# A change to a kernel

A Trainium2 kernel in raw Bass. Each change is traced through the code before it is run; then its result is given, and at the end why.

## The inputs

The reference program's inputs, by name, type and shape:

~~~text
x: float32 [2, 2048, 512]
cond_1024: float32 [2, 512]
L0_cond_Wx: float32 [512, 512]
L0_cond_Wh: float32 [512, 512]
L0_cond_b: float32 [512]
L0_ffn_w1: float32 [2048, 512]
L0_ffn_b1: float32 [2048]
L0_ffn_w2: float32 [512, 2048]
L0_ffn_b2: float32 [512]
~~~

## The kernel

This version passes the check below. Parts that the changes do not touch are left out, as marked.

~~~python
from contextlib import ExitStack
import concourse.bass as bass
from concourse import mybir
ALU = mybir.AluOpType
ACT = mybir.ActivationFunctionType
F32 = mybir.dt.float32
BF16 = mybir.dt.bfloat16
F16 = mybir.dt.float16
U16 = mybir.dt.uint16
I16 = mybir.dt.int16
I32 = mybir.dt.int32
AX_X = mybir.AxisListType.X
AX_XY = mybir.AxisListType.XY
AX_XYZ = mybir.AxisListType.XYZ
P = 128
BATCH, T, D, F = 2, 2048, 512, 2048
KT = D // P
FT = F // P
COLS = P
CHUNKS = COLS // BATCH
STEPS = T // CHUNKS
# ... lines 22 to 27 left out
WH_SCALE = 256.0
SEAM_TOL = 2.0 ** -17
GTOK = 512
NTOK = BATCH * T
GROUPS = NTOK // GTOK
# ... lines 33 to 36 left out
HALF = GTOK // 2
# ... lines 38 to 44 left out
KEPT, SPILL = 4, 3
LAST = 4
HELD = (8, 9, 10, 11)
PLACE = {0: 0, 1: 1, 2: 2, 3: 3, 5: 0, 6: 1, 7: 2}
SPILLED = (5, 6, 7)
TURNS = (1, 5, 6, 7, 3, 0, 2, LAST)
TOKENS = (5, 3, 6, 4, 7, 0, 1, 2)
def tokens(g):
    return TOKENS[g]
STORED_AT = {1: 1, 5: 0, 6: 3, 7: 0, 3: 3, 0: 0, 2: 2}
Q_SLOT = {6: 5, 7: 4, 3: 0, 0: 1, 2: 2, LAST: 6}
AHEAD = 2
assert GROUPS == KEPT + SPILL + 1
QUARTERS = 4
# ... lines 59 to 64 stand in the diff
BESIDE_FIX = {4: (0, 3), 5: (3, 6), 6: (6, 9), 7: (9, 12), 8: (12, 15), 9: (15, 18),
              10: (18, 20), 11: (20, 23), 12: (23, 26)}
def holder_of(i):
    before = [e for e in range(i) if FIRST_BANK[e] == FIRST_BANK[i]]
    return before[-1] if before else None
# ... lines 70 to 72 left out
LATE = HELD[0]
SCALED_PAIRS = (GROUPS - 1) * PAIRS + LATE // 2
EPS = 1e-8
ROUND = 1.5 * 2.0 ** 23
ACT_MAX = 255.0
# ... lines 78 to 80 left out
HQ_RING = 8
OWN = (0, 4, 8, 12)
Y_RING = KT
# ... lines 84 to 89 left out
def rnn_ffn_program(nc, xT, h0T, wx, wh, bT, w1, b1T, w2, b2T, ident, yT):
    with ExitStack() as ctx:
        def sb(name, shape, dt):
            return ctx.enter_context(nc.sbuf_tensor(name, shape, dt))
        def sem(name):
            return ctx.enter_context(nc.semaphore(name))
# ... lines 96 to 98 left out
        def part(at, words, dtype=F32):
            area = arena[:, at:at + words]
            return area if dtype == F32 else area.bitcast(dtype)
# ... lines 102 to 127 left out
        keep_words = FT * GTOK
        keep_at = xw_words + D - keep_words
        assert keep_at + KEPT * keep_words == work + keep_words
        keep_flat = part(keep_at, KEPT * keep_words)
        keep = keep_flat.rearrange("p (g f t) -> p g f t", g=KEPT, f=FT)
        rings = work + keep_words
        hidden = part(rings, HQ_RING * GTOK // 2, U16).rearrange("p (r t) -> p r t", r=HQ_RING)
        hq = part(rings, HQ_RING * GTOK // 2, F16).rearrange("p (r t) -> p r t", r=HQ_RING)
        q_second_ints = part(rings, KT * GTOK // 2, U16).rearrange("p (k t) -> p k t", k=KT)
        q_second = part(rings, KT * GTOK // 2, F16).rearrange("p (k t) -> p k t", k=KT)
        first_at = xw_words + D
        assert first_at == keep_at + STORED_AT[TURNS[0]] * keep_words
        q_first_ints = part(first_at, KT * GTOK // 2, U16).rearrange("p (k t) -> p k t", k=KT)
        q_first = part(first_at, KT * GTOK // 2, F16).rearrange("p (k t) -> p k t", k=KT)
        u_own = part(rings + HQ_RING * GTOK // 2, GTOK, I16).rearrange(
# ... lines 143 to 149 stand in the diff
        w1_words = sb("w1_words", [P, KT * F // 2], F32)
        w1t = w1_words[:, :].bitcast(F16).rearrange("p (k f) -> p k f", k=KT)
        wx_sums = w1_words[:, 0:4 * 2 * HALF].rearrange("p (i k n) -> p i k n", i=4, k=2)
        w2t = sb("w2t", [P, FT, D], F16)
        w1_ints = w2t
        x_done = x_in[:, X_ORDER[2]:X_ORDER[2] + 2]
# ... lines 156 to 161 stand in the diff
            return last_keep[:, last_at(f):last_at(f) + 2, :]
        spill = nc.dram_tensor("spill", (SPILL, P, keep_words), F32, kind="Internal").ap()
        id32 = sb("id32", [P, P], F32)
        ones = sb("ones", [1, P], F32)
        b_sb = sb("b_sb", [P, KT], F32)
# ... lines 167 to 187 left out
        s_hid_inv = sb("s_hid_inv", [P, 1], F32)
# ... lines 189 to 195 left out
        scale1 = sb("scale1", [P, FT], F32)
        bias1 = sb("bias1", [P, FT], F32)
        s2 = sb("s2", [P, KT], F32)
        s2_inv = sb("s2_inv", [P, KT], F32)
        s2_bits = sb("s2_bits", [P, KT], F32)
        bq2 = sb("bq2", [P, KT], F32)
        t2 = sb("t2", [P, KT], F32)
        bank = ctx.enter_context(nc.psum_tensor("bank", [P, 8, 512], F32))
# ... lines 204 to 273 left out
        spilled = [sem(f"spilled{n}") for n in range(QUARTERS)]
        fetched = [sem(f"fetched{n}") for n in range(QUARTERS)]
# ... lines 276 to 278 left out
        hid_spread = sem("hid_spread")
        sums_scale_ready = sem("sums_scale_ready")
        scales1_ready = sem("scales1_ready")
        scales2_ready = sem("scales2_ready")
# ... lines 283 to 288 stand in the diff
        y_ready = sem("y_ready")
        xb_landed = [sem(f"xb_landed{k}") for k in range(KT)]
        xb_begun = sem("xb_begun")
        xb_ready = sem("xb_ready")
        y_stored = [sem(f"y_stored{k}") for k in range(KT)]
        xT_v = xT.rearrange("(k p) (g t) -> g p k t", p=P, t=GTOK)
        yT_v = yT.rearrange("(k p) (g t) -> g k p t", p=P, t=GTOK)
        xTk_v = xT.rearrange("(k p) (g t) -> g k p t", p=P, t=GTOK)
        w1_v = w1.rearrange("(i a p) d -> i p a d", a=4, p=P)
# ... lines 298 to 300 left out
        def while_flagged(engine, flag, repair, then):
            with engine.If(flag != 0):
                with engine.Fori(1, CHUNKS) as r:
# ... lines 304 to 323 left out
        block = ctx.enter_context(nc.Block())
        @block.sync
        def _(sp):
# ... lines 327 to 331 left out
            def load_x(i, par, first=False):
                if not first:
                    sp.wait_ge(x_landed[par], (i - 2) * 8 if par == 0 else (i - 1) * 8)
                nc.sync.dma_start(x_in[:, X_ORDER[i]], xT_v[X_ORDER[i]]).then_inc(x_landed[par], 16)
            def load_w(g, par, piece):
                sp.wait_ge(w_in_free, g + 1)
                nc.sync.dma_start(*piece).then_inc(w_landed[par], 16)
# ... lines 339 to 355 left out
            sp.wait_ge(product[3], GROUPS - 1)
            sp.wait_ge(w_in_free, 2 + KT)
            for n in range(FT):
                nc.sync.dma_start_transpose(w1t[:, :, n * P:(n + 1) * P],
                                            w1_ints[:, n, :]).then_inc(w1_turned, 16)
            sp.wait_ge(w1_turned, 16 * FT)
            sp.wait_ge(w_in_free, 2 + 2 * KT)
            for i in range(KT):
                nc.sync.dma_start_transpose(w2t[:, :, i * P:(i + 1) * P],
                                            w2_ints[:, i, :]).then_inc(w2_turned, 16)
            piece = keep_words // QUARTERS
            per = PAIRS // QUARTERS
            for s, g in enumerate(SPILLED):
                for n in range(QUARTERS):
                    sp.wait_ge(acc_kept, ACC_RING + TURNS.index(g) * PAIRS + (n + 1) * per)
                    if s > 0:
                        sp.wait_ge(spilled[n], 16 * s)
# ... lines 373 to 406 stand in the diff
        def _(pool):
            nc.gpsimd.dma_start(states[:, 0, :, 0:BATCH], h0T).then_inc(h0_in, 16)
            nc.gpsimd.dma_start(b1_sb[:, :], b1T).then_inc(b12_in, 16)
            nc.gpsimd.dma_start(b2_sb[:, :], b2T).then_inc(b12_in, 16)
            nc.gpsimd.memset(ones[:, :], 1.0).then_inc(ones_set, 1)
            nc.gpsimd.memset(ones_col[:, :], 1.0).then_inc(ones_set, 1)
            def x_sums(i):
# ... lines 414 to 416 left out
                elif i > 2:
# ... lines 418 to 420 left out
                done = 4 * (i - 1)
                nc.gpsimd.tensor_tensor(x_sum(i, 1), x_part(i, 0, 1), x_part(i, 0, 0),
                                        ALU.subtract).then_inc(x_sums_ready, 1)
                pool.wait_ge(x_sums_ready, done + 1)
                nc.gpsimd.tensor_tensor(x_sum(i, 3), x_part(i, 1, 1), x_part(i, 0, 1),
                                        ALU.subtract).then_inc(x_sums_ready, 1)
                nc.gpsimd.tensor_tensor(x_sum(i, 2), x_part(i, 1, 1), x_sum(i, 1),
                                        ALU.subtract).then_inc(x_sums_ready, 1)
                pool.wait_ge(x_sums_ready, done + 3)
                nc.gpsimd.tensor_tensor(x_sum(i, 4), x_part(i, 1, 0), x_sum(i, 2),
                                        ALU.subtract).then_inc(x_sums_ready, 1)
# ... lines 432 to 442 stand in the diff
            pe.sem_inc(acc_kept, ACC_RING)
            pe.sem_inc(hq_used, HQ_RING)
            pe.sem_inc(y_ready, Y_RING)
            pe.sem_inc(y_half, 1)
            def idle_products(n, at, weights, source):
                for _ in range(n):
                    nc.tensor.matmul(bank[:, at, :], weights, source, start=True, stop=True)
            pe.wait_ge(idle_set, 1)
            idle_products(IDLE_START, 7, idle_in[:, 0:P], idle_in)
            def half_product(n, at, weights, x_half, first=False):
                for k in range(2):
                    for j in range(2):
                        mm = nc.tensor.matmul(bank[:, at, j * HALF:(j + 1) * HALF],
                                              weights[:, k, j * P:(j + 1) * P], x_half[:, k, :],
                                              start=(first and j == 0 and k == 0), stop=(k == 1),
                                              skip_group_check=True)
# ... lines 459 to 470 left out
            def guess_step(s):
                n = s - (STEPS - GUESS)
                pe.wait_ge(guess_laid, n)
                for j in range(KT):
                    for k in range(KT):
                        if j == 0 and k % 2 == 0:
                            pe.wait_ge(guess_ready, 2 * (n - 1) + k // 2 + 1)
                        mm = nc.tensor.matmul(guess_bank(s, j), wh_high[:, k, j * P:(j + 1) * P],
                                              guess[:, (n - 1) % 2, k, 0:SEAM], start=False,
                                              stop=(k == KT - 1), skip_group_check=True)
                    if j % 2 == 1:
                        mm.then_inc(guess_z, 1)
            def products(n, at, state):
# ... lines 484 to 488 left out
                for j in range(KT):
                    for k in range(2, KT):
                        if j == 0:
                            pe.wait_ge(state_ready, n * KT + k + 1)
                        mm = nc.tensor.matmul(bank[:, at + j, 0:COLS],
                                              wh_sb[:, k, j * P:(j + 1) * P], state(k),
                                              start=False, stop=(k == KT - 1))
                    mm.then_inc(z_ready, 1)
# ... lines 497 to 504 left out
            def fix_step(t):
                def add(j, k):
# ... lines 507 to 517 left out
                for j, k in ((0, 2), (0, 3), (1, 2), (1, 3)):
                    mm = add(j, k)
                mm.then_inc(fixed_z, 1)
                for j, k in ((2, 1), (2, 2), (2, 3), (3, 1), (3, 2), (3, 3)):
                    mm = add(j, k)
                mm.then_inc(fixed_z, 1)
            for k in range(KT):
                pe.wait_ge(wx_in[k], 16)
                pe.wait_ge(x0_in[k], 16)
                for j in range(KT):
                    mm = nc.tensor.matmul(bank[:, j, :], wx_sb[:, k, j * P:(j + 1) * P],
                                          x_in[:, X_ORDER[0], k, :], start=(k == 0),
                                          stop=(k == KT - 1))
                    if k == KT - 1:
                        mm.then_inc(xw_acc, 1)
# ... lines 533 to 598 left out
            def turn_stat(n, at):
                pe.wait_ge(stat_ready, n + 1)
                nc.tensor.transpose(bank[0:1, at, 0:P], stat[:, :], id32[:, :]).then_inc(stat_turned, 1)
            def spread_guess():
                pe.wait_ge(row_ready, 1)
                nc.tensor.matmul(bank[:, SCALE_BANK, 0:1], ones[:, :], guess_row[:, :], start=True,
                                 stop=True).then_inc(stat_spread, 1)
            def count_seams(n, width):
                pe.wait_ge(seams_judged, n + 1)
                nc.tensor.matmul(bank[0:1, COUNT_BANK, 0:width], ones_col[:, :], seam_over[:, 0:width],
                                 start=True, stop=True).then_inc(seams_counted, 1)
            pe.wait_ge(wh_in, 16)
            pe.wait_ge(h0_in, 16)
            pe.wait_ge(small_in, 32)
            pe.wait_ge(ones_set, 2)
            pe.wait_ge(state_ready, KT)
# ... lines 615 to 621 stand in the diff
            bits.then_inc(fix_bits_set, 1)
            def first_product(f, k, states_in, at):
                return nc.tensor.matmul(bank[:, at, :], w1t[:, k, f * P:(f + 1) * P],
                                        states_in[:, k, :], start=(k == 0), stop=(k == KT - 1))
            def unchecked_product(n, made):
                i, k = n // KT, n % KT
                mm = first_product(first_tile(i), k, q_first, FIRST_BANK[i])
                if i % 2 == 1 and k == KT - 1:
                    mm.then_inc(made, 1)
# ... lines 631 to 659 left out
            def first_pair(states_in, pair, made, last=False):
                for f in (2 * pair, 2 * pair + 1):
                    for k in range(KT):
                        mm = first_product(f, k, states_in, f % 8)
                    if last and f == FT - 2:
                        mm.then_inc(half_ready, 1)
                mm.then_inc(made, 1)
            def first_products(turn, states_in, last=False):
                for pair in range(PAIRS):
                    pe.wait_ge(acc_kept, turn * PAIRS + pair + 1)
# ... lines 670 to 678 left out
            def repair(r):
                pe.wait_ge(acc_kept, ACC_RING + PAIRS)
                pe.wait_ge(seams_moved, r)
                pe.sem_inc(repair_begun, 1)
# ... lines 683 to 686 left out
                pe.sem_inc(flag_seen, 1)
            def first_again():
# ... lines 689 to 696 left out
                pe.wait_ge(kept_again, PAIRS)
# ... lines 698 to 701 left out
            for pair in range(SECOND_UNCHECKED, PAIRS):
# ... lines 703 to 706 left out
                else:
                    pe.wait_ge(acc_kept, PAIRS + pair + 1)
# ... lines 709 to 722 left out
            nc.tensor.transpose(bank[0:1, HIDDEN_BANK, 0:P], s_hid[:, :], id32[:, :]).then_inc(
# ... lines 724 to 731 left out
            def second_product(g, f, d):
                return nc.tensor.matmul(bank[:, 4 + d, :], w2t[:, f, d * P:(d + 1) * P],
                                        hq[:, f % HQ_RING, :], start=(f == 0), stop=(f == FT - 1))
            def wait_hidden(g, f):
                first = f - f % 2
                mine = sum(o < first for o in OWN)
                if first in OWN:
                    pe.wait_ge(own_ready, g * len(OWN) + mine + 1)
                else:
                    pe.wait_ge(relu_ready, g * (PAIRS - len(OWN)) + first // 2 - mine + 1)
            def opening_products(g):
                for f in range(2):
# ... lines 744 to 750 stand in the diff
                    second_product(g, f, KT - 1).then_inc(hq_used, 1)
            def last_products(g):
                for d in range(KT):
                    for f in range(FT - TOGETHER, FT):
                        if d == 0:
                            wait_hidden(g, f)
                        mm = second_product(g, f, d)
                        if d == KT - 1:
                            mm.then_inc(hq_used, 1)
                    if d < KT - 1:
                        mm.then_inc(y_acc, 1)
            def second_products(g):
                opening_products(g)
                for f in range(2, FT - TOGETHER):
                    wait_hidden(g, f)
                    for d in range(KT):
# ... lines 767 to 774 stand in the diff
            for k in range(KT):
                nc.scalar.dma_start(x_in[:, X_ORDER[0], k, :], x0_v[k]).then_inc(x0_in[k], 16)
            act.wait_ge(small_in, 32)
            def keep_direct(j):
                act.wait_ge(xw_acc, j + 1)
                first = X_ORDER[0] * SLOTS_PER_GROUP
                nc.scalar.activation(xw[:, first:first + SLOTS_PER_GROUP, j, :],
                                     bank[:, j, :].rearrange("p (s c) -> p s c", c=COLS),
                                     ACT.Identity, bias=b_sb[:, j:j + 1]).then_inc(xw_kept, 1)
            def keep_half(i, r, t, kept):
                out = xw_part(i, r, t)
                for j in range(2):
                    nc.scalar.activation(
                        out[:, :, j, :], bank[:, chain_bank(i), j * HALF:(j + 1) * HALF].rearrange(
                            "p (s c) -> p s c", c=COLS),
                        ACT.Identity, bias=b_sb[:, 2 * r + j:2 * r + j + 1]).then_inc(kept, 1)
# ... lines 791 to 809 left out
            def lay_guess(s):
# ... lines 811 to 819 left out
                src = xw[:, s].rearrange("p (a k) c -> p a k c", a=2)
                nc.scalar.activation(laid[:, :, :, 0:SEAM], src[:, :, :, 0:SEAM], ACT.Identity,
                                     scale=WH_SCALE).then_inc(guess_laid, 1)
            def guess_tanh(s):
                n = s - (STEPS - GUESS)
                for a in range(2):
                    act.wait_ge(guess_z, 2 * (n - 1) + a + 1)
                    if s < STEPS - 1:
                        nc.scalar.activation(guess[:, n % 2, 2 * a:2 * a + 2, 0:SEAM],
                                             guess_pair(s, a), ACT.Tanh,
                                             scale=1.0 / WH_SCALE).then_inc(guess_ready, 1)
                        continue
                    for j in range(2 * a, 2 * a + 2):
                        nc.scalar.activation(states[:, 0, j, BATCH:COLS], guess_pair(s, a)[:, j % 2],
                                             ACT.Tanh, scale=1.0 / WH_SCALE).then_inc(state_ready, 1)
# ... lines 835 to 889 left out
            def lay_fixed(t):
# ... lines 891 to 894 left out
                nc.scalar.activation(laid, fixed[:, t - 1].rearrange("p (a k) c -> p a k c", a=2),
                                     ACT.Identity, scale=WH_SCALE).then_inc(fixed_laid, 1)
            def fix_tanh(t):
                for a in range(2):
                    at = 4 + 2 * (t % 2) + a
                    act.wait_ge(fixed_z, 2 * (t - 1) + a + 1)
                    nc.scalar.activation(fixed[:, t - 1, 2 * a:2 * a + 2, :],
                                         bank[:, at, 0:2 * COLS].rearrange("p (k c) -> p k c", k=2),
                                         ACT.Tanh,
                                         scale=1.0 / WH_SCALE).then_inc(fixed_ready, 1)
            def keep_tile(out, f, at, cols=slice(0, GTOK)):
                return nc.scalar.activation(out[:, cols], bank[:, at, cols], ACT.Identity,
                                            bias=bq1[:, f:f + 1], scale=s1_bits[:, f:f + 1])
# ... lines 908 to 924 left out
            def first_pairs_kept(first, end):
                for pair in range(first, end):
                    act.wait_ge(acc_ready, pair + 1)
                    if first_tile(2 * pair + 1) == FIXED - 1:
                        act.wait_ge(error_ready, 2 * FIXED + 2)
                    keep_first(2 * pair).then_inc(first_kept, 1)
                    keep_first(2 * pair + 1).then_inc(acc_kept, 1)
            for t in range(1, FIXED + 1):
# ... lines 933 to 939 left out
                elif t == 8:
                    keep_first(0, slice(HALF, GTOK)).then_inc(first_kept, 1)
                elif t == 9:
                    keep_first(1, slice(0, HALF))
                elif t == 10:
                    keep_first(1, slice(HALF, GTOK)).then_inc(acc_kept, 1)
# ... lines 946 to 951 left out
            def repair(r):
# ... lines 953 to 957 left out
                act.sem_inc(flag_seen, 1)
            def kept_once_more():
                act.wait_ge(scales_again, 1)
                for pair in range(PAIRS):
                    act.wait_ge(made_again, pair + 1)
                    keep_first(2 * pair)
                    keep_first(2 * pair + 1).then_inc(kept_again, 1)
                act.wait_ge(made_again, PAIRS + SECOND_UNCHECKED)
# ... lines 966 to 972 left out
            for turn, g in enumerate(TURNS[:-1]):
# ... lines 974 to 980 left out
                if turn == 2:
                    act.wait_ge(q_ready, KT + SPILL)
                for pair in range(PAIRS):
                    act.wait_ge(acc_ready, turn * PAIRS + pair + 1)
                    if turn >= 2:
                        act.wait_ge(kept_seen, (turn - 2) * PAIRS + pair + 1)
                    if staged and pair % (PAIRS // QUARTERS) == 0:
                        act.wait_ge(spilled[pair * QUARTERS // PAIRS], (staged[-1] + 1) * 16)
                    f = 2 * pair
                    keep_pair(keep[:, at, f:f + 2, :], f)
            for pair in range(PAIRS):
                f = 2 * pair
                if f not in HELD:
                    act.wait_ge(acc_ready, (GROUPS - 1) * PAIRS + pair + 1)
                    if f > HELD[-1]:
                        act.wait_ge(acc_seen, pair - HELD[0] // 2 + 1)
# ... lines 997 to 1035 stand in the diff
                ins.then_inc(link, 1)
                dve.wait_ge(link, value)
            nc.vector.memset(idle_in, 0.0).then_inc(idle_set, 1)
            nc.vector.memset(seam_over[:, 3:4], 0.0)
            dve.sem_inc(w_in_free, 2)
            W_LINKS = 6
            def begin_integers(g, scales, inverses, absmax, first, n):
                par = g % 2
                dve.wait_ge(w_landed[par], g * 8 + (16 - 8 * par))
                src = w_in[:, par, :].rearrange("p (a d) -> p a d", a=n)
                cols = slice(first, first + n)
                linked(nc.vector.tensor_reduce(absmax[:, cols], src, AX_X, ALU.max,
# ... lines 1048 to 1052 left out
                for a in range(n):
                    last = nc.vector.tensor_scalar(src[:, a, :], src[:, a, :],
# ... lines 1055 to 1057 left out
            def end_integers(g, ints):
# ... lines 1059 to 1063 left out
                dve.sem_inc(w_in_free, 1)
# ... lines 1065 to 1069 left out
            def end(g):
# ... lines 1071 to 1080 left out
            nc.vector.tensor_tensor(wx_sums[:, 2], wx_part(0, 0), wx_part(0, 1),
                                    ALU.subtract).then_inc(wx_sums_ready, 1)
            nc.vector.tensor_tensor(wx_sums[:, 3], wx_part(1, 0), wx_sums[:, 1],
                                    ALU.subtract).then_inc(wx_sums_ready, 1)
# ... lines 1085 to 1091 left out
            def add_part(i, at, r, t, added):
                kept = xw_part(i, r, t).rearrange("p s j c -> p j s c")
                nc.vector.tensor_tensor(kept, bank[:, at, :].rearrange("p (j s c) -> p j s c", j=2,
                                                                       c=COLS),
                                        kept, ALU.add).then_inc(added, 1)
# ... lines 1097 to 1208 left out
            def check_seams(r):
                base = (r - 1) * SEAM_LINKS + 3
                done = (r + 1) * (STEPS * KT) + KT
# ... lines 1212 to 1242 left out
            def quantise(turn, ints, ready):
                states_of = group_states(TURNS[turn])
                for k in range(KT):
                    last = nc.vector.tensor_scalar(ints[:, k].rearrange("p (s c) -> p s c", c=COLS),
# ... lines 1247 to 1306 left out
            for a, slot in ((0, FIXED), (1, STEPS)):
                last = nc.vector.tensor_reduce(slot_max[:, slot:slot + 1],
# ... lines 1309 to 1322 left out
            def repair(r):
# ... lines 1324 to 1326 left out
                dve.sem_inc(repair_begun, 1)
# ... lines 1328 to 1333 left out
                dve.sem_inc(flag_seen, 1)
            def scaled_again():
# ... lines 1336 to 1339 left out
                dve.sem_inc(row_known, 1)
                dve.wait_ge(acc_ready, PAIRS + SECOND_UNCHECKED)
                dve.wait_ge(acc_kept, ACC_RING + PAIRS)
# ... lines 1343 to 1352 left out
                dve.sem_inc(scales_again, 1)
                dve.wait_ge(kept_again, PAIRS)
# ... lines 1355 to 1358 left out
            for turn, g in enumerate(TURNS):
                if turn + AHEAD < GROUPS:
                    quantise_ahead(turn + AHEAD)
                for pair in range(LATE // 2 if g == LAST else PAIRS):
                    f = first_tile(2 * pair) if turn == 0 else 2 * pair
                    dve.wait_ge(acc_kept, ACC_RING + turn * PAIRS + pair + 1)
                    source = last_pair(f) if g == LAST else keep[:, STORED_AT[g], f:f + 2, :]
# ... lines 1366 to 1368 left out
            for f, width in ((LATE, 2), (LATE + 2, 2), (LATE + 4, 2), (LATE + 6, 1), (LATE + 7, 1)):
                if f == FT - 2:
                    dve.wait_ge(half_ready, 1)
                else:
                    dve.wait_ge(acc_ready, (GROUPS - 1) * PAIRS + f // 2 + 1)
                last = nc.vector.tensor_reduce(late_max[:, f - LATE:f - LATE + width],
                                               bank[:, f % 8:f % 8 + width, :], AX_X, ALU.max)
                if f != FT - 2:
                    last.then_inc(acc_seen, 1)
            dve.wait_ge(kept_seen, SCALED_PAIRS)
            dve.wait_ge(acc_seen, PAIRS - HELD[0] // 2)
            chain(nc.vector.tensor_tensor(late_max[:, :], late_max[:, :], s1_bits[:, LATE:FT],
                                          ALU.mult))
            chain(nc.vector.tensor_tensor(hid_parts[:, SCALED_PAIRS:], late_max[:, :],
                                          bq1[:, LATE:FT], ALU.add))
            nc.vector.tensor_reduce(s_hid[:, :], hid_parts[:, :], AX_X, ALU.max).then_inc(hid_ready, 1)
            dve.wait_ge(hid_turned, 1)
            nc.vector.tensor_reduce(stat_row[:, 0:1], bank[0:1, HIDDEN_BANK, 0:P], AX_X,
                                    ALU.max).then_inc(hid_row, 1)
            dve.wait_ge(hid_spread, 1)
# ... lines 1389 to 1437 stand in the diff
            bias_steps(chain, b2_sb, s2_inv, t2)
            quantised_bias(chain, bq2, b2_sb, s2, t2)
# ... lines 1440 to 1454 stand in the diff
    from concourse.bass_utils import run_bass_kernel_spmd
    def steps_first(a):
        a = np.asarray(a).reshape(BATCH, CHUNKS, STEPS, D)
        return np.ascontiguousarray(a.transpose(3, 2, 1, 0).reshape(D, NTOK))
    def by_partition(a, tiles):
        return np.ascontiguousarray(np.asarray(a).reshape(tiles, P).T)
# ... lines 1461 to 1481 left out
~~~

## The check

Each version is built for the chip and then run in the instruction-level simulator with its race detector on. The run must end, and the outputs must be finite and agree with the reference within bounds. A version can fail by a data race, a semaphore race, a deadlock, NaN or inf, wrong values, a read of memory that it has not written, or a refusal by the build. The simulator fills memory that was never written with NaN and refuses most reads of bytes that still belong to an earlier tile.

## Change 1, to the kernel above

~~~diff
--- before.py
+++ after.py
@@ -59,6 +59,12 @@
 PAIRS = FT // 2
 LAST_TURN = GROUPS - 1
 SECOND_UNCHECKED = 2
+ORDER = (LAST, 3, 0, 5, 1, 6, 2, 7)
+BY_QUARTERS = (2, 4, 6)
+PLAIN = (0, 1, 3, 5, 7)
+HALF_F = FT // 2
+CHAIN_BANK, PLAIN_BANK, OTHER_BANK = 0, 1, 2
+TAKEN = 5
 FIRST_BANK = (0, 1, 2, 3, 0, 1, 6, 4, 5, 2, 3, 0, 1, 6, 4, 5)
 SCALE_ROW_BANK, SCALE_BANK = 0, 1
 ROW_BANK, COUNT_BANK = 7, 7
@@ -143,7 +149,28 @@
             "p (r t) -> p r t", r=2)
         last_tiles = FT - len(HELD)
         last_keep = part(0, last_tiles * GTOK).rearrange("p (f t) -> p f t", f=last_tiles)
-        xb = part(last_tiles * GTOK, KT * GTOK).rearrange("p (k t) -> p k t", k=KT)
+        xb_pair = [part(at, KT * GTOK).rearrange("p (k t) -> p k t", k=KT)
+                   for at in (last_tiles * GTOK, 0)]
+        def xb(n):
+            return xb_pair[n % 2]
+        quarter_words = keep_words // QUARTERS
+        assert KT * GTOK == quarter_words and last_tiles * GTOK == 3 * quarter_words
+        places = ([quarter_words, 2 * quarter_words]
+                  + [keep_at + 3 * keep_words + n * quarter_words for n in range(QUARTERS)]
+                  + [keep_at + n * quarter_words for n in range(QUARTERS)]
+                  + [keep_at + keep_words + n * quarter_words for n in range(2)])
+        def fetched_pair(g, f):
+            at = places[SPILLED.index(g) * QUARTERS + f // QUARTERS] + f % QUARTERS * GTOK
+            return part(at, 2 * GTOK).rearrange("p (e t) -> p e t", e=2)
+        def whole_ints(g, pair):
+            return part(keep_at + g * keep_words + pair * GTOK, GTOK, U16).rearrange(
+                "p (e t) -> p e t", e=2)
+        def whole_part(g, c, t):
+            half = part(keep_at + g * keep_words + c * HALF_F * GTOK // 2, HALF_F * GTOK // 2, F16)
+            return half.rearrange("p (f t u) -> p f t u", f=HALF_F, t=2)[:, :, t, :]
+        def whole_sum(g, m):
+            at = keep_at + g * keep_words + keep_words // 2 + (m - 1) * HALF_F * HALF // 2
+            return part(at, HALF_F * HALF // 2, F16).rearrange("p (f u) -> p f u", f=HALF_F)
         y_scaled = part((last_tiles + KT) * GTOK, GTOK)
         assert (last_tiles + KT + 1) * GTOK <= keep_at
         assert Q_SLOT[LAST] * KT * GTOK // 2 >= last_tiles * GTOK
@@ -156,6 +183,13 @@
         assert X_ORDER[3] == X_ORDER[2] + 1
         w2_ints = x_done.bitcast(F16).rearrange("p g k t -> p (g k t)").rearrange(
             "p (i f) -> p i f", i=KT)
+        w2_words = HALF_F * HALF // 2
+        assert 4 * w2_words == KT * F // 2
+        def w2_part(c, r):
+            return w2t[:, c * HALF_F:(c + 1) * HALF_F, r * HALF:(r + 1) * HALF]
+        def w2_sum(m):
+            area = w1_words[:, m * w2_words:(m + 1) * w2_words].bitcast(F16)
+            return area.rearrange("p (f n) -> p f n", f=HALF_F)
         def last_at(f):
             return f if f < HELD[0] else f - len(HELD)
         def last_pair(f):
@@ -283,6 +317,11 @@
         relu_ready = sem("relu_ready")
         own_rounded = sem("own_rounded")
         own_ready = sem("own_ready")
+        whole_made = sem("whole_made")
+        whole_sums = sem("whole_sums")
+        w2_sums = sem("w2_sums")
+        quarter_made = sem("quarter_made")
+        quarter_taken = sem("quarter_taken")
         hq_used = sem("hq_used")
         y_acc = sem("y_acc")
         y_half = sem("y_half")
@@ -373,34 +412,45 @@
                     at = STORED_AT[g] * keep_words + n * piece
                     nc.sync.dma_start(spill[s, :, n * piece:(n + 1) * piece],
                                       keep_flat[:, at:at + piece]).then_inc(spilled[n], 16)
-            def fetch(s, quarters):
-                sp.wait_ge(relu_ready, (s + 1) * (PAIRS - len(OWN)))
-                sp.wait_ge(own_ready, (s + 1) * len(OWN))
-                for n in quarters:
-                    sp.wait_ge(spilled[n], 16 * SPILL)
-                    if s > 0:
-                        sp.wait_ge(fetched[n], 16 * s)
-                    at = PLACE[SPILLED[s]] * keep_words + n * piece
-                    nc.sync.dma_start(keep_flat[:, at:at + piece],
-                                      spill[s, :, n * piece:(n + 1) * piece]).then_inc(fetched[n], 16)
-            def store(g):
+            def fetch(k):
+                s, n = k // QUARTERS, k % QUARTERS
+                if k < 2:
+                    sp.wait_ge(relu_ready, PAIRS - len(OWN))
+                    sp.wait_ge(own_ready, len(OWN))
+                elif k < 2 + QUARTERS:
+                    sp.wait_ge(relu_ready, 2 * (PAIRS - len(OWN)))
+                    sp.wait_ge(own_ready, 2 * len(OWN))
+                else:
+                    sp.wait_ge(quarter_made, 7 if k < 2 + 2 * QUARTERS else 14)
+                sp.wait_ge(spilled[n], 16 * SPILL)
+                if s > 0:
+                    sp.wait_ge(fetched[n], 16 * s)
+                nc.sync.dma_start(part(places[k], quarter_words),
+                                  spill[s, :, n * piece:(n + 1) * piece]).then_inc(fetched[n], 16)
+            def store(n):
                 for d in range(KT):
-                    sp.wait_ge(y_ready, Y_RING + g * KT + d + 1)
-                    nc.sync.dma_start(yT_v[tokens(g), d], xb[:, d]).then_inc(y_stored[d], 16)
-            def load_again(g):
+                    sp.wait_ge(y_ready, Y_RING + n * KT + d + 1)
+                    nc.sync.dma_start(yT_v[tokens(ORDER[n]), d], xb(n)[:, d]).then_inc(y_stored[d], 16)
+            def load_again(n):
                 for d in range(KT):
-                    sp.wait_ge(y_stored[d], g * 16)
-                    nc.sync.dma_start(xb[:, d], xTk_v[tokens(g), d]).then_inc(xb_landed[d], 16)
+                    if n > 1:
+                        sp.wait_ge(y_stored[d], (n - 1) * 16)
+                    nc.sync.dma_start(xb(n)[:, d], xTk_v[tokens(ORDER[n]), d]).then_inc(xb_landed[d], 16)
             sp.wait_ge(acc_ready, GROUPS * PAIRS)
-            for d in range(KT):
-                nc.sync.dma_start(xb[:, d], xTk_v[tokens(0), d]).then_inc(xb_landed[d], 16)
-            for g in range(2 * SPILL):
-                store(g)
-                load_again(g + 1)
-                fetch(g // 2, (0, 1) if g % 2 == 0 else (2, 3))
-            store(GROUPS - 2)
-            load_again(GROUPS - 1)
-            store(GROUPS - 1)
+            load_again(0)
+            sp.wait_ge(relu_ready, 1)
+            sp.wait_ge(own_ready, 1)
+            load_again(1)
+            fetches = {0: (0, 1), 1: (2, 3, 4), 2: (5, 6, 7), 3: (8, 9), 4: (10, 11)}
+            for n in range(GROUPS):
+                if n == 0:
+                    for k in fetches[0]:
+                        fetch(k)
+                store(n)
+                if n + 2 < GROUPS:
+                    load_again(n + 2)
+                for k in fetches.get(n, ()) if n > 0 else ():
+                    fetch(k)
             for d in range(KT):
                 sp.wait_ge(y_stored[d], 16 * GROUPS)
         @block.gpsimd
@@ -432,11 +482,10 @@
             for i in range(1, GROUPS):
                 x_sums(i)
             pool.wait_ge(scales2_ready, 1)
-            with pool.Fori(0, GROUPS) as g:
+            for n in range(GROUPS):
                 for d in range(KT):
-                    pool.wait_ge(xb_landed[d], g * 16 + 16)
-                    pool.sem_inc(xb_begun, 1)
-                    nc.gpsimd.tensor_scalar(xb[:, d], xb[:, d], bq2[:, d:d + 1], None,
+                    pool.wait_ge(xb_landed[d], n * 16 + 16)
+                    nc.gpsimd.tensor_scalar(xb(n)[:, d], xb(n)[:, d], bq2[:, d:d + 1], None,
                                             ALU.add).then_inc(xb_ready, 1)
         @block.tensor
         def _(pe):
@@ -615,7 +664,7 @@
             main_pass(0)
             pe.wait_ge(w2_turned, 16 * KT)
             def keep_going(n, at=IDLE_BANK):
-                idle_products(n, at, w1t[:, 0, 0:P], w1t[:, 0, 0:GTOK])
+                idle_products(n, at, w2t[:, 0, 0:P], w2t[:, 0, 0:GTOK])
             for at in range(4, 8):
                 bits = nc.tensor.matmul(bank[:, at, 0:2 * COLS], w1t[:, 0, 0:P],
                                         w1t[:, 0, 0:2 * COLS], start=True, stop=True)
@@ -744,7 +793,8 @@
                     wait_hidden(g, f)
                     for d in range(KT - 1):
                         if f == 0:
-                            pe.wait_ge(y_ready, g * KT + d + 1)
+                            if g > 0:
+                                pe.wait_ge(y_ready, Y_RING + PLAIN[g - 1] * KT + d + 1)
                         second_product(g, f, d)
                 pe.wait_ge(y_half, g + 1)
                 for f in range(2):
@@ -767,8 +817,39 @@
                         mm = second_product(g, f, d)
                     mm.then_inc(hq_used, 1)
                 last_products(g)
-            with pe.Fori(0, GROUPS) as g:
-                second_products(g)
+            def quarter_product(at, weights, hidden_quarter, first=False):
+                for f in range(HALF_F):
+                    for j in range(2):
+                        mm = nc.tensor.matmul(bank[:, at, j * HALF:(j + 1) * HALF],
+                                              weights[:, f, j * P:(j + 1) * P], hidden_quarter[:, f, :],
+                                              start=(first and f == 0 and j == 0),
+                                              stop=(f == HALF_F - 1), skip_group_check=True)
+                mm.then_inc(quarter_made, 1)
+            def products_by_quarters(i):
+                g = ORDER[BY_QUARTERS[i]]
+                pe.wait_ge(whole_made, (i + 1) * PAIRS)
+                if i > 0:
+                    pe.wait_ge(y_ready, Y_RING + (BY_QUARTERS[i - 1] + 1) * KT)
+                quarter_product(CHAIN_BANK, w2_part(0, 0), whole_part(g, 0, 0), first=True)
+                quarter_product(PLAIN_BANK, w2_part(1, 0), whole_part(g, 1, 0), first=True)
+                pe.wait_ge(w2_sums, 2)
+                pe.wait_ge(whole_sums, 4 * i + 3)
+                pe.wait_ge(quarter_taken, TAKEN * i + 1)
+                quarter_product(CHAIN_BANK, w2_sum(1), whole_sum(g, 2))
+                quarter_product(OTHER_BANK, w2_sum(0), whole_sum(g, 1), first=True)
+                pe.wait_ge(w2_sums, 4)
+                pe.wait_ge(quarter_taken, TAKEN * i + 3)
+                quarter_product(CHAIN_BANK, w2_sum(2), whole_sum(g, 3))
+                pe.wait_ge(quarter_taken, TAKEN * i + 4)
+                quarter_product(OTHER_BANK, w2_sum(3), whole_part(g, 1, 1))
+                pe.wait_ge(whole_sums, 4 * i + 4)
+                pe.wait_ge(quarter_taken, TAKEN * i + 5)
+                quarter_product(CHAIN_BANK, w2_part(1, 1), whole_sum(g, 4))
+            for n in range(GROUPS):
+                if n in BY_QUARTERS:
+                    products_by_quarters(BY_QUARTERS.index(n))
+                else:
+                    second_products(PLAIN.index(n))
         @block.scalar
         def _(act):
             x0_v = xTk_v[X_ORDER[0]]
@@ -997,39 +1078,63 @@
                     keep_pair(last_keep[:, last_at(f):last_at(f) + 2, :], f,
                               first_kept=spare_kept if f % 8 == SPARE_BANK and f > HELD[-1] else None)
             act.wait_ge(scales1_ready, 1)
-            def relus(g, source, fetches=None, first=False):
-                for f in range(0, FT, 2):
-                    if f == 4 and not first:
-                        scale_output(g - 1)
-                    if f in OWN:
-                        continue
-                    if fetches is not None:
-                        act.wait_ge(fetched[f * QUARTERS // FT], fetches * 16)
-                    act.wait_ge(hq_used, g * FT + f + 2)
-                    if source is None and f in HELD:
-                        for e in range(2):
-                            made = nc.scalar.activation(
-                                hidden[:, (f + e) % HQ_RING, :], bank[:, (f + e) % 8, :], ACT.Relu,
-                                bias=bias1[:, f + e:f + e + 1], scale=scale1[:, f + e:f + e + 1])
-                    else:
-                        src = last_pair(f) if source is None else source(f)
-                        made = nc.scalar.activation(hidden[:, f % HQ_RING:f % HQ_RING + 2, :], src,
-                                                    ACT.Relu, scale=s_hid_inv[:, 0:1])
-                    made.then_inc(relu_ready, 1)
-            def scale_output(g):
+            def hidden_source(g, f):
+                if g == LAST:
+                    return last_pair(f)
+                return fetched_pair(g, f) if g in SPILLED else keep[:, g, f:f + 2, :]
+            def ring_pair(i, f):
+                g = ORDER[PLAIN[i]]
+                if g in SPILLED:
+                    act.wait_ge(fetched[f // QUARTERS], (SPILLED.index(g) + 1) * 16)
+                act.wait_ge(hq_used, i * FT + f + 2)
+                if g == LAST and f in HELD:
+                    for e in range(2):
+                        made = nc.scalar.activation(
+                            hidden[:, (f + e) % HQ_RING, :], bank[:, (f + e) % 8, :], ACT.Relu,
+                            bias=bias1[:, f + e:f + e + 1], scale=scale1[:, f + e:f + e + 1])
+                else:
+                    made = nc.scalar.activation(hidden[:, f % HQ_RING:f % HQ_RING + 2, :],
+                                                hidden_source(g, f), ACT.Relu,
+                                                scale=s_hid_inv[:, 0:1])
+                made.then_inc(relu_ready, 1)
+            def whole_pairs(i, first, end):
+                g = ORDER[BY_QUARTERS[i]]
+                for pair in range(first, end):
+                    if pair > 0:
+                        act.wait_ge(whole_made, i * PAIRS + pair)
+                    nc.scalar.activation(whole_ints(g, pair), keep[:, g, 2 * pair:2 * pair + 2, :],
+                                         ACT.Relu, scale=s_hid_inv[:, 0:1]).then_inc(whole_made, 1)
+            def scale_output(i):
                 d = KT - 1
-                act.wait_ge(hq_used, HQ_RING + g * FT + FT)
-                act.wait_ge(y_ready, Y_RING + g * KT)
+                act.wait_ge(hq_used, HQ_RING + i * FT + FT)
+                act.wait_ge(y_ready, Y_RING + PLAIN[i] * KT)
                 nc.scalar.mul(y_scaled[:, :], bank[:, 4 + d, :],
                               s2_bits[:, d:d + 1]).then_inc(y_half, 1)
-            relus(0, lambda f: keep[:, 0, f:f + 2, :], first=True)
+            ring_pair(0, 2)
+            ring_pair(0, 6)
+            whole_pairs(0, 0, 2)
             act.wait_ge(scales2_ready, 1)
-            with act.Fori(1, LAST) as g:
-                relus(g, lambda f: keep[:, g, f:f + 2, :])
-            relus(LAST, None)
-            with act.Fori(SPILLED[0], GROUPS) as g:
-                relus(g, lambda f: keep[:, g - SPILLED[0], f:f + 2, :],
-                      fetches=g - (SPILLED[0] - 1))
+            ring_pair(0, 10)
+            whole_pairs(0, 2, 4)
+            ring_pair(0, 14)
+            whole_pairs(0, 4, 6)
+            ring_pair(1, 2)
+            scale_output(0)
+            ring_pair(1, 6)
+            whole_pairs(0, 6, 8)
+            ring_pair(1, 10)
+            ring_pair(1, 14)
+            for i in range(len(BY_QUARTERS)):
+                ring_pair(i + 2, 2)
+                scale_output(i + 1)
+                ring_pair(i + 2, 6)
+                if i + 1 < len(BY_QUARTERS):
+                    whole_pairs(i + 1, 0, 6)
+                    ring_pair(i + 2, 10)
+                    whole_pairs(i + 1, 6, 8)
+                else:
+                    ring_pair(i + 2, 10)
+                ring_pair(i + 2, 14)
         @block.vector
         def _(dve):
             def linked(ins, link, value):
@@ -1389,49 +1494,77 @@
             chain(nc.vector.tensor_scalar(s_hid[:, :], bank[:, HIDDEN_BANK, P:P + 1], EPS,
                                           1.0 / ACT_MAX, ALU.max, ALU.mult))
             linked(nc.vector.reciprocal(s_hid_inv[:, :], s_hid[:, :]), scales1_ready, 1)
-            def output(g, tiles, last=False):
+            def output(i, tiles, last=False):
+                n = PLAIN[i]
                 for d in tiles:
-                    dve.wait_ge(xb_ready, g * KT + d + 1)
+                    dve.wait_ge(xb_ready, n * KT + d + 1)
                     if d == KT - 1 and not last:
-                        dve.wait_ge(y_half, 1 + g + 1)
-                        nc.vector.tensor_tensor(xb[:, d], y_scaled[:, :], xb[:, d],
+                        dve.wait_ge(y_half, 1 + i + 1)
+                        nc.vector.tensor_tensor(xb(n)[:, d], y_scaled[:, :], xb(n)[:, d],
                                                 ALU.add).then_inc(y_ready, 1)
                         continue
                     if d < KT - 1:
-                        dve.wait_ge(y_acc, g * (KT - 1) + d + 1)
+                        dve.wait_ge(y_acc, i * (KT - 1) + d + 1)
                     else:
-                        dve.wait_ge(hq_used, HQ_RING + g * FT + FT)
+                        dve.wait_ge(hq_used, HQ_RING + i * FT + FT)
                     nc.vector.scalar_tensor_tensor(
-                        out=xb[:, d], in0=bank[:, 4 + d, :], scalar=s2_bits[:, d:d + 1],
-                        in1=xb[:, d], op0=ALU.mult, op1=ALU.add).then_inc(y_ready, 1)
-            def hidden_pair(g, f, source):
-                dve.wait_ge(hq_used, g * FT + f + 2)
+                        out=xb(n)[:, d], in0=bank[:, 4 + d, :], scalar=s2_bits[:, d:d + 1],
+                        in1=xb(n)[:, d], op0=ALU.mult, op1=ALU.add).then_inc(y_ready, 1)
+            def ring_pair(i, f):
+                g = ORDER[PLAIN[i]]
+                if g in SPILLED:
+                    dve.wait_ge(fetched[f // QUARTERS], (SPILLED.index(g) + 1) * 16)
+                if g == LAST and f in HELD:
+                    for e in range(2):
+                        nc.vector.tensor_scalar(u_own[:, e, :], bank[:, (f + e) % 8, :],
+                                                scale1[:, f + e:f + e + 1], bias1[:, f + e:f + e + 1],
+                                                ALU.mult, ALU.add).then_inc(own_rounded, 1)
+                    dve.wait_ge(own_rounded, 2)
+                    dve.wait_ge(hq_used, i * FT + f + 2)
+                    nc.vector.tensor_scalar(hidden[:, f % HQ_RING:f % HQ_RING + 2, :], u_own[:, :, :],
+                                            0.0, ACT_MAX, ALU.max, ALU.min).then_inc(own_ready, 1)
+                    return
+                dve.wait_ge(hq_used, i * FT + f + 2)
+                if g == LAST:
+                    source = last_pair(f)
+                else:
+                    source = fetched_pair(g, f) if g in SPILLED else keep[:, g, f:f + 2, :]
                 nc.vector.tensor_scalar(hidden[:, f % HQ_RING:f % HQ_RING + 2, :], source,
                                         s_hid_inv[:, :], 0.0, ALU.mult,
                                         ALU.max).then_inc(own_ready, 1)
-            def held_pair(g, f):
-                for e in range(2):
-                    nc.vector.tensor_scalar(u_own[:, e, :], bank[:, (f + e) % 8, :],
-                                            scale1[:, f + e:f + e + 1], bias1[:, f + e:f + e + 1],
-                                            ALU.mult, ALU.add).then_inc(own_rounded, 1)
-                dve.wait_ge(own_rounded, 2)
-                dve.wait_ge(hq_used, g * FT + f + 2)
-                nc.vector.tensor_scalar(hidden[:, f % HQ_RING:f % HQ_RING + 2, :], u_own[:, :, :], 0.0,
-                                        ACT_MAX, ALU.max, ALU.min).then_inc(own_ready, 1)
-            def hidden_group(g, source, fetches=None):
-                for f in OWN:
-                    if f == 4:
-                        output(g - 1, range(KT - 1))
-                    if f == 8:
-                        output(g - 1, range(KT - 1, KT))
-                    if fetches is not None:
-                        dve.wait_ge(fetched[f * QUARTERS // FT], fetches * 16)
-                    if source is None and f in HELD:
-                        held_pair(g, f)
-                    else:
-                        hidden_pair(g, f, last_pair(f) if source is None else source(f))
-            for f in OWN[:2]:
-                hidden_pair(0, f, keep[:, 0, f:f + 2, :])
+            def w2_sum_made(m, a, b, op):
+                if m in (1, 3):
+                    dve.wait_ge(w2_sums, m)
+                nc.vector.tensor_tensor(w2_sum(m), a, b, op).then_inc(w2_sums, 1)
+            def sums_of_whole(i):
+                g = ORDER[BY_QUARTERS[i]]
+                dve.wait_ge(whole_made, (i + 1) * PAIRS)
+                def difference(m, a, b):
+                    nc.vector.tensor_tensor(whole_sum(g, m), a, b, ALU.subtract).then_inc(whole_sums, 1)
+                difference(1, whole_part(g, 0, 1), whole_part(g, 0, 0))
+                difference(3, whole_part(g, 1, 1), whole_part(g, 0, 1))
+                dve.wait_ge(whole_sums, 4 * i + 1)
+                difference(2, whole_part(g, 1, 1), whole_sum(g, 1))
+                dve.wait_ge(whole_sums, 4 * i + 3)
+                difference(4, whole_part(g, 1, 0), whole_sum(g, 2))
+            def take(i, made, r, t, at, done):
+                n = BY_QUARTERS[i]
+                dve.wait_ge(quarter_made, 7 * i + made)
+                if made > 1:
+                    dve.wait_ge(quarter_taken, TAKEN * i + min(made - 1, TAKEN))
+                for j in range(2):
+                    d = 2 * r + j
+                    dve.wait_ge(xb_ready, n * KT + d + 1)
+                    block = xb(n)[:, d, t * HALF:(t + 1) * HALF]
+                    added = nc.vector.scalar_tensor_tensor(
+                        out=block, in0=bank[:, at, j * HALF:(j + 1) * HALF],
+                        scalar=s2_bits[:, d:d + 1], in1=block, op0=ALU.mult, op1=ALU.add)
+                    if done is y_ready:
+                        added.then_inc(y_ready, 1)
+                if done is quarter_taken:
+                    added.then_inc(quarter_taken, 1)
+            ring_pair(0, OWN[0])
+            ring_pair(0, OWN[1])
             chain(nc.vector.tensor_scalar(s2[:, :], w2_scale[:, :], s_hid[:, :], None, ALU.mult))
             chain(nc.vector.reciprocal(s2_inv[:, :], s2[:, :]))
             chain(nc.vector.tensor_scalar(s2_bits[:, :], s2[:, :], 1.0 / BITS_UNIT, None, ALU.mult))
@@ -1440,15 +1573,35 @@
             chain(nc.vector.tensor_scalar(scale1[:, :], s1_bits[:, :], s_hid_inv[:, :], None, ALU.mult))
             chain(nc.vector.tensor_scalar(bias1[:, :], bq1[:, :], s_hid_inv[:, :], None, ALU.mult))
             dve.sem_inc(scales2_ready, 1)
-            for f in OWN[2:]:
-                hidden_pair(0, f, keep[:, 0, f:f + 2, :])
-            with dve.Fori(1, LAST) as g:
-                hidden_group(g, lambda f: keep[:, g, f:f + 2, :])
-            hidden_group(LAST, None)
-            with dve.Fori(SPILLED[0], GROUPS) as g:
-                hidden_group(g, lambda f: keep[:, g - SPILLED[0], f:f + 2, :],
-                             fetches=g - (SPILLED[0] - 1))
-            output(GROUPS - 1, range(KT), last=True)
+            ring_pair(0, OWN[2])
+            w2_sum_made(0, w2_part(0, 1), w2_part(1, 1), ALU.add)
+            ring_pair(0, OWN[3])
+            w2_sum_made(1, w2_sum(0), w2_part(0, 0), ALU.subtract)
+            ring_pair(1, OWN[0])
+            output(0, range(KT - 1))
+            ring_pair(1, OWN[1])
+            output(0, range(KT - 1, KT))
+            ring_pair(1, OWN[2])
+            w2_sum_made(2, w2_part(0, 0), w2_part(0, 1), ALU.subtract)
+            w2_sum_made(3, w2_part(1, 0), w2_sum(1), ALU.subtract)
+            ring_pair(1, OWN[3])
+            sums_of_whole(0)
+            for i in range(len(BY_QUARTERS)):
+                output(i + 1, range(KT))
+                take(i, 1, 0, 0, CHAIN_BANK, quarter_taken)
+                take(i, 2, 0, 0, PLAIN_BANK, quarter_taken)
+                ring_pair(i + 2, OWN[0])
+                take(i, 3, 0, 1, CHAIN_BANK, quarter_taken)
+                take(i, 4, 1, 1, OTHER_BANK, quarter_taken)
+                ring_pair(i + 2, OWN[1])
+                take(i, 5, 1, 1, CHAIN_BANK, quarter_taken)
+                take(i, 6, 0, 1, OTHER_BANK, y_ready)
+                take(i, 7, 1, 0, CHAIN_BANK, y_ready)
+                ring_pair(i + 2, OWN[2])
+                if i + 1 < len(BY_QUARTERS):
+                    sums_of_whole(i + 1)
+                ring_pair(i + 2, OWN[3])
+            output(len(PLAIN) - 1, range(KT), last=True)
 def kernel(**inputs):
     import numpy as np
     import concourse.bacc as bacc
~~~

### Trace

1. Hunks in order.
- Constants: ORDER (4,3,0,5,1,6,2,7), BY_QUARTERS (2,4,6), PLAIN (0,1,3,5,7), banks 0, 1 and 2, TAKEN 5.
- Arena: `xb` becomes two buffers `xb(n)`; `places`, `fetched_pair`, `whole_ints`, `whole_part` and `whole_sum` are views of the arena.
- `w2_part` and `w2_sum`: the sums lie in `w1_words`.
- Five new semaphores.
- SP: `fetch(k)`, `store(n)`, `load_again(n)` and their order, on `xb_landed`, `y_stored`, `fetched`.
- Pool: unrolled bias add; `xb_begun` increment gone.
- PE: `keep_going` reads `w2t`; `y_ready` index; `quarter_product` and the new order.
- ACT: `ring_pair`, `whole_pairs`, `scale_output`.
- DVE: `output`, `ring_pair`, sums, `take`, final order.

2. Arena numbers. A slot is 16 × 512 = 8192 words and a quarter 2048. The xw area is 32 × 4 × 128 = 16384 words, so `keep_at` is 16384 + 512 − 8192 = 8704. `xb(0)` is words 6144–8191, `xb(1)` 0–2047, `y_scaled` 8192–8703. `xb(1)` overlays tiles 0–3 of `last_keep`. Does its load wait for their readers? `sp.wait_ge(relu_ready, 1)` covers f=2,3, the first ACT pair, and `sp.wait_ge(own_ready, 1)` covers f=0,1. Closed.

3. Fetch targets. k=0,1 go to words 2048 and 4096, tiles of LAST; relu 4 and own 4 mean all its pairs are read. k=2–5 go to slot 3, group 3, read by relu 8 and own 8. k=6–9 go to slot 0 after `quarter_made` 7, k=10,11 to slot 1 after 14. Each position makes seven `quarter_product` calls, so 7 and 14 are right. `fetched[n]` is taken to 16·s before the next fetch on it.

4. In-place integers. `whole_ints` for pair p writes words 512p to 512p+511 and reads 1024p to 1024p+1023. Pair 0 overlaps its own input, with each write at or behind its read. Pair 1 writes 512–1023, read by pair 0, and waits `whole_made` ≥ 1; pair 7 writes 3584–4095, read by pair 3, and waits 7. The sums lie in words 4096–8191, written after `whole_made` 8. No unordered overwrite.

5. Is the seven-product algebra right? With A(r,c) = `w2_part(c, r)` and B(c,t) = `whole_part(g, c, t)`: sums 0–3 are A21+A22, that −A11, A11−A21, A12−S2. The hidden sums are T1 = B12−B11, T2 = B22−T1, T3 = B22−B12, and B21−T2. CHAIN holds A11B11, then +S2T2, +S3T3, +A22(B21−T2). OTHER holds S1T1, then +S4B22. Takes give C11 = CHAIN + PLAIN, C12 = U2 + P5 + P3, C22 = P5 + U3, C21 = last CHAIN. All four quarters are correct.

6. Banks. Product 3 rewrites bank 0 after `quarter_taken` ≥ 5i+1; product 5 after 5i+3; product 6 rewrites bank 2 after 5i+4; product 7 after 5i+5. For i=1, `y_ready` ≥ 4 + 12 = 16 covers takes 6 and 7 of i=0. At i=0 the held tiles of banks 0–2 were read before `wait_hidden` let `second_products(0)` finish. With start only at f=0, j=0, the j=1 half finds clear bits and overwrites, as the Trainium skill's PSUM page states. Repeated adds into one block wait `quarter_taken` min(made−1, 5), which covers 1→2, 4→5 and 3→6.

7. `w2_sum` in `w1_words`: DVE writes sum 0 after `ring_pair(0, 8)`, whose `hq_used` wait of 10 shows PE past its first products; the idle products now read `w2t`. Sums 1 and 3 wait for 1 and 3; PE waits 2 and 4.

8. Deadlock? `output(1)` at d=3 needs `y_half` 3, from `scale_output(1)`, behind ACT `ring_pair(2, 2)`, which needs `fetched[0]` ≥ 16: k=0 is issued before `store(0)`. ACT `ring_pair(2, 10)` needs k=2, after `store(1)`, which needs only `output(1)`. `scale_output(2)` needs `y_ready` 16, met by take 7 of i=0, which precedes `output(2)`. At the end, k=10,11 follow `store(4)`, the takes of i=1. No cycle among the printed waits.

9. Now `xb_landed[d]`. Previously one buffer was reloaded only after `sp.wait_ge(y_stored[d], g * 16)`, and that store came after load g−1 had landed and been used. The new code issues
`load_again(0)`, `sp.wait_ge(relu_ready, 1)`, `sp.wait_ge(own_ready, 1)`, `load_again(1)`.
For n=1 the line `if n > 1:` skips the `y_stored` wait. Both DMAs add 16 to the same `xb_landed[d]`. Is load 1 ordered after load 0 has landed? `relu_ready` comes from `ring_pair(0, 2)`, which waits `hq_used`, with `scales1_ready` earlier; `own_ready` comes from `ring_pair(0, 0)`, with the same sort of waits. Neither depends on `xb_landed` or `xb_ready`: Pool is the only printed reader of `xb_landed`, and its `xb_ready` is first awaited by `output(0, ...)`, later on DVE. So nothing orders them.

10. The reader is `pool.wait_ge(xb_landed[d], n * 16 + 16)`. At n=0 it wants 16. With both loads in flight, some engines' increments from load 0 and some from load 1 can make 16 while part of `xb(0)` is missing. The Trainium skill's DMA page describes exactly this: a DMA increments through up to 16 engines that finish independently, and completion is not FIFO per issuing queue, so two DMAs in flight on one semaphore can fill an intermediate count between them. Sharing the SP queue does not close it.

11. `load_again(2)` waits `y_stored[d]` ≥ 16, proof that load 0 landed. For n=7, `y_stored` ≥ 96 proves load 5. The surrounding code keeps the discipline elsewhere: `load_x` waits on `x_landed[par]` for the previous load although each load has its own `x_in` slot, and `fetch` waits `fetched[n]`.

12. `y_stored` by contrast: `load_again(2)` waits 16 before `store(1)` is issued, and the last wait wants all 128. Closed.

13. Weighing. Algebra, banks, placement and wait cycles hold on the printed lines. The fault is the pair of outstanding loads counted by one semaphore with an intermediate wait; lack of ordering holds in the program itself, whatever the timing. A data race on `xb(0)` is its consequence, but the wait that mixed increments can meet is the first thing to be reported. Forecast: a semaphore race on `xb_landed`.

Verdict before the run: it fails with a semaphore race (chance of passing: 9 in 100).

### Result

The version failed with a semaphore race.

~~~text
SemaphoreRace: Pool (I-384) waits for semaphore $211 xb_landed0 >= 16, which can be met by SP (I-144) (incremented it to 16) and also by SP (I-150) (incremented it to 32): on hardware the wait may pass after either.
~~~

## Trying a fix

Steps 9 to 11 found it: Pool (I-384) waits `xb_landed0` >= 16, which SP (I-144), the load to 16, or SP (I-150), the next load to 32, can meet. The repair must order each load after its predecessor's landing, for every `n` above 0, while retaining both buffers.

~~~diff
--- before.py
+++ after.py
@@ -434,4 +434,6 @@
             def load_again(n):
                 for d in range(KT):
+                    if n > 0:
+                        sp.wait_ge(xb_landed[d], n * 16)
                     if n > 1:
                         sp.wait_ge(y_stored[d], (n - 1) * 16)
~~~

Each load adds to `xb_landed[d]` only after the full count `n * 16` of the loads before it, so its increments follow those that Pool's wait counts. Every load waited for is already issued and needs nothing from SP afterwards, so no cycle arises. No space or semaphore is added. The remaining risk is a second fault in the new quarter products or left-out code, hidden by the first report; the printed waits favour passing. Chance of passing: 76 in 100.

The patched version passed the check.

The run bears out the cause and the forecast in the simulator; the patched version was not run on a chip. The patch cures the fault: both buffers stay, and Pool's waits are unchanged. "The repair must order each load after its predecessor's landing" is too strong, since a semaphore per buffer would also serve. The patch gives up the overlap of loads 0 and 1 of one `d`, which separate semaphores would keep.

## Why change 1 failed

The deciding rule is on the Trainium skill's DMA page: only the full count of a DMA shows that its data landed, so two in flight on one semaphore can pass an intermediate wait early. An increment outside that count is safe when ordered after the wait or after the counted increments. Before the change, the single `xb` was reloaded only after `y_stored[d], g * 16`, which gave that order.

A chip is exposed too: Pool could add `bq2` to stale bytes that the DMA then overwrites. No run shows how often.

The trace in hindsight. The forecast before the first run was right, by the true cause. Steps 9 and 10 decided it, and both hold. Recounted: `y_stored` 16 for load 2 and 96 for load 7, which prove loads 0 and 5; fetch gates 7 and 14; `y_ready` 16 at i=1; `y_half` 3 for `output(1)`. Step 11's later trips are not named by the message. Step 13 expected the semaphore report before a data race on `xb(0)`; the result bears that out. The pass of the patched version also supports steps 4 to 8 in the simulator, although step 8 covered printed waits only.

To carry over. When one DMA buffer becomes two, check whether both loads still increment one semaphore. A reader's wait for an intermediate count needs the earlier load proved landed before the next is issued, or a semaphore per buffer whose own loads are kept in that order, as the `y_stored` waits keep them here.
